# Own-feature term of the GNN layer (W product, bias) moved from the closing output loop into the main body loop, with its semaphores between ACT, PE and DVE redrawn

A Trainium2 kernel in raw Bass, reviewed for correctness before it was run.

## The reference

~~~python
import numpy as np
import jax
import jax.numpy as jnp
def _softmax(x, axis=-1):
    return jax.nn.softmax(x, axis=axis)
def _gelu(x):
    return jax.nn.gelu(x, approximate=True)
def _silu(x):
    return jax.nn.silu(x)
def _sigmoid(x):
    return jax.nn.sigmoid(x)
def _layernorm(x, axis=-1, eps=1e-05):
    m = jnp.mean(x, axis=axis, keepdims=True)
    v = jnp.var(x, axis=axis, keepdims=True)
    return (x - m) / jnp.sqrt(v + eps)
def _scatter_add(tgt, idx, src, axis=0):
    return tgt.at[idx].add(src)
def _segment_sum(src, seg, n):
    return jax.ops.segment_sum(src, seg, n)
kernel_name = 'mk_gnn_preln_d1_gnn_r8_f1d2cb'
def setup_inputs(seed: int=0):
    np.random.seed(seed)
    _w = jnp.asarray
    def _rec_inputs():
        import jax
        import jax.numpy as jnp
        _gk = jax.random.key(seed)
        x = -0.000202 + 1 * jax.random.normal(jax.random.fold_in(_gk, 1), (6250, 128), jnp.float32)
        src = jax.random.randint(jax.random.fold_in(_gk, 2), (100000,), 0, 6250, jnp.int32)
        dst = jax.random.randint(jax.random.fold_in(_gk, 3), (100000,), 0, 6250, jnp.int32)
        _o = jnp.argsort(dst, stable=True)
        src = src[_o]
        dst = dst[_o]
        edge_attr_128 = -8.16379e-05 + 0.999858 * jax.random.normal(jax.random.fold_in(_gk, 12), (100000, 128), jnp.float32)
        return (x, src, dst, edge_attr_128)
    x, src, dst, edge_attr_128 = _rec_inputs()
    def _L0_gnn_setup():
        import jax, jax.numpy as jnp
        import numpy as np
        N_NODES = 6250
        N_EDGES = 100000
        NODE_DIM = 128
        EDGE_DIM = 128
        OUT_FEATS = 128
        key = jax.random.key(seed)
        k1, k2, k3, k4, k5, k6 = jax.random.split(key, 6)
        node_features = jax.random.normal(k1, (N_NODES, NODE_DIM), dtype=jnp.float32)
        edge_features = jax.random.normal(k2, (N_EDGES, EDGE_DIM), dtype=jnp.float32)
        src = jax.random.randint(k3, (N_EDGES,), 0, N_NODES, dtype=jnp.int32)
        dst = jax.random.randint(k4, (N_EDGES,), 0, N_NODES, dtype=jnp.int32)
        in_dim = 2 * NODE_DIM + EDGE_DIM
        W = jax.random.normal(k5, (OUT_FEATS, in_dim), dtype=jnp.float32) / np.sqrt(in_dim)
        b = jax.random.normal(k6, (OUT_FEATS,), dtype=jnp.float32) * 0.01
        return {'node_features': node_features, 'edge_features': edge_features, 'src': src, 'dst': dst, 'W': W, 'b': b}
    _L0_gnn_all = _L0_gnn_setup()
    _L0_gnn_in = {k: v for k, v in _L0_gnn_all.items() if k in ('W', 'b')}
    del _L0_gnn_all
    return {'x': x, 'src': src, 'dst': dst, 'edge_attr_128': edge_attr_128, 'L0_gnn_W': _L0_gnn_in['W'], 'L0_gnn_b': _L0_gnn_in['b']}
def reference(x, src, dst, edge_attr_128, L0_gnn_W, L0_gnn_b):
    import jax
    import jax.numpy as jnp
    def _L0_gnn_ref(node_features, edge_features, src, dst, W, b):
        import jax, jax.numpy as jnp
        import numpy as np
        N_NODES = 6250
        N_EDGES = 100000
        NODE_DIM = 128
        EDGE_DIM = 128
        OUT_FEATS = 128
        agg_src = jax.ops.segment_sum(node_features[src], dst, num_segments=N_NODES)
        agg_edge = jax.ops.segment_sum(edge_features, dst, num_segments=N_NODES)
        h = jnp.concatenate([node_features, agg_src, agg_edge], axis=1)
        h = h @ W.T + b
        return jax.nn.relu(h)
    h = jnp.maximum(_layernorm(x, axis=-1), 0.0)
    x = x + _L0_gnn_ref(h, edge_attr_128, src, dst, L0_gnn_W, L0_gnn_b)
    return x
_drawn_inputs = setup_inputs
def setup_inputs(seed=0):
    import zlib
    import numpy as np
    out = dict(_drawn_inputs(seed))
    spreads = {}
    factors = {'L0_gnn_b': 25.993}
    for name, (base, spread) in spreads.items():
        noise = np.random.default_rng([zlib.crc32(name.encode()), seed]).standard_normal(out[name].shape)
        drawn = base * np.exp(spread * noise) if base else spread * noise
        out[name] = jnp.asarray(drawn.astype(out[name].dtype))
    for name, factor in factors.items():
        out[name] = (out[name] * factor).astype(out[name].dtype)
    return out
~~~

## The kernel before

This version passed the check below.

Parts that the change does not touch are left out, as marked.

~~~python
from contextlib import ExitStack
import concourse.bass as bass
import concourse.mybir as mybir
FP32, BF16, FP16, I32 = mybir.dt.float32, mybir.dt.bfloat16, mybir.dt.float16, mybir.dt.int32
ALU = mybir.AluOpType
ACT = mybir.ActivationFunctionType
AX = mybir.AxisListType
ds = bass.ds
P = 128
N, E, F = 6250, 100000, 128
EPS = 1e-5
NT = -(-N // P)
NLAST = N - (NT - 1) * P
CH = 7
NCH = NT // CH
assert NT == NCH * CH
J = 5
SUB = P * J
ROW = 2 * SUB
TPR = ROW // P
ROWS = E // ROW
TAIL0 = ROWS * ROW
TJ = 2
TP = (E - TAIL0) // TJ
ROWP = ROWS + 2
STEPS = 2
RPS = 3
GRPS = RPS - 1
SPS = 2 * RPS
RPB, SPB = STEPS * RPS, STEPS * SPS
GPB = STEPS * GRPS
GSLOTS = 2 * GRPS
BODIES = ROWS // RPB
assert ROWS == BODIES * RPB
CPB = STEPS * TPR
APS = SPS + TPR
WIN = 64
CW = 13
WMID, CMID = (WIN - 1) / 2, (CW - 1) / 2
HI = 50
HALF = HI // 2 * CW
PARTS = 3
SLOTS = 3
HOTS = SPS
HOTS_AHEAD = 4
SPLITS = 4
CHOTS = TPR
EARLY = 4
TURN = 4
assert TURN * BODIES >= NT and RPB % SLOTS == 0 and SPB % HOTS == 0
GW = 448
GWINS = -(-N // GW)
GP, GJ = 125, 5
GSTEPS = E // (GP * GJ)
GPARTS = [(v, min(v + 5, GWINS)) for v in range(0, GWINS, 5)]
assert 5 * GSTEPS * GJ * 16 < 2 ** 16
assert GSTEPS * GP * GJ == E
ACCW = max(GW * GWINS, N + WIN)
FB = 4
def gnn_program(nc, x, src, dst, edge, W, b, out):
    nc.disable_value_cache = True
    ctx = ExitStack()
    with ctx:
        def sb(name, shape, dt):
            return ctx.enter_context(nc.sbuf_tensor(name, shape, dt))
        def sem(name):
            return ctx.enter_context(nc.semaphore(name))
        h_dram = nc.dram_tensor("h_table", [N, PARTS * F], BF16, kind="Internal").ap()
# ... lines 69 to 88 left out
        w_in = sb("w_in", [P, 3 * F], FP32)
        wt = sb("wt", [P, 3, F], FP32)
        b_all = sb("b_all", [P, F], FP32)
        eps = sb("eps", [P, 1], FP32)
        stats = sb("stats", [P, NT, 6], FP32)
# ... lines 94 to 115 left out
        splits = gathered[:, :, :, :].rearrange("p k j f -> p (k j f)").bitcast(FP32)[:, 0:SPLITS * CH * F].rearrange(
            "p (k t f) -> p k t f", k=SPLITS, f=F)
        dst_f, src_f, lo_f = (edge_rows[0:ROWS, k, :, :].rearrange("p b n -> p (b n)") for k in range(3))
        dst_i, src_i, lo_i = (v.bitcast(I32) for v in (dst_f, src_f, lo_f))
        count_ps = ctx.enter_context(nc.psum_tensor("count_ps", [P, 4, 512], FP32))
        win_ps = ctx.enter_context(nc.psum_tensor("win_ps", [P, 2, 512], FP32))
        apply_ps = ctx.enter_context(nc.psum_tensor("apply_ps", [P, 512], FP32))
        turn_ps = ctx.enter_context(nc.psum_tensor("turn_ps", [P, 512], FP32))
        x_in = [sem(f"x_in{c}") for c in range(NCH)]
        w_ld, ids_in, small_in = sem("w_ld"), sem("ids_in"), sem("small_in")
        zero_tail, consts = sem("zero_tail"), sem("consts")
        iota_done, eye = sem("iota_done"), sem("eye")
        mv_ready, std_ready, scale_ready, h_ready = (sem(n) for n in ("mv_ready", "std_ready", "scale_ready", "h_ready"))
        hi_ready, res_ready, mid_ready, parts_ready = (sem(n) for n in ("hi_ready", "res_ready", "mid_ready", "parts_ready"))
        staged_ready, turned, turn_copied = sem("staged_ready"), sem("turned"), sem("turn_copied")
        h_stored = sem("h_stored")
        dve_step, pool_step = sem("dve_step"), sem("pool_step")
        dst_rel, src_ready, outside_ready = sem("dst_rel"), sem("src_ready"), sem("outside_ready")
        ids_ready, ids_t, ids_copied = sem("ids_ready"), sem("ids_t"), sem("ids_copied")
        wt_ps, wt_ready = sem("wt_ps"), sem("wt_ready")
        flag_ps, flag_ready = sem("flag_ps"), sem("flag_ready")
        acc_zero = sem("acc_zero")
        edges_in = [sem(f"edges_in{k}") for k in range(SLOTS)]
        idx_in = [sem(f"idx_in{k}") for k in range(GPB)]
        rows_in = [sem(f"rows_in{k}") for k in range(GSLOTS)]
        hot_ready, subs_done = sem("hot_ready"), sem("subs_done")
        chot_ready, counted, counts_ready = sem("chot_ready"), sem("counted"), sem("counts_ready")
        applied, acc_step = sem("applied"), sem("acc_step")
        gathers_begun = sem("gathers_begun")
        tail_in, tail_gathered, tail_hot_ready = sem("tail_in"), sem("tail_gathered"), sem("tail_hot_ready")
        tail_done, sums_ready = sem("tail_done"), sem("sums_ready")
# ... lines 147 to 151 left out
        x_back = [sem(f"x_back{c}") for c in range(2)]
        last_done, last_sum, last_out, out_ready, stored = (sem(n) for n in ("last_done", "last_sum", "last_out", "out_ready", "stored"))
        def in_use(r):
            return P if r < NT - 1 else NLAST
        def x_tiles(v, t0, t1):
            return v[t0 * P:t1 * P, :].rearrange("(t p) f -> p t f", p=P)
        g_edges = edge_rows[0:GP, 0, 0, :]
        g_gathered = gathered[0:GP, 0, :, :]
# ... lines 160 to 164 left out
        g_hots_bf = hot_code[0:GP, :, :].rearrange("p c w -> p (c w)")[:, 0:GJ * GW].rearrange("p (j w) -> p j w", j=GJ)
        g_iota_i, g_zero = (gathered[:, k, :, :].rearrange("p j f -> p (j f)")[:, 0:2 * GW].bitcast(I32 if k == 1 else FP32)
                            for k in (1, 2))
        g_zero = g_zero[0:1, :]
# ... lines 169 to 175 left out
        def _(sp):
            for c in range(NCH):
                if c < NCH - 1:
                    sp.dma_start(h[:, c * CH:(c + 1) * CH, :], x_tiles(x, c * CH, (c + 1) * CH)).then_inc(x_in[c], 16)
                else:
                    sp.dma_start(h[:, c * CH:NT - 1, :], x_tiles(x, c * CH, NT - 1)).then_inc(x_in[c], 16)
                    sp.wait_ge(zero_tail, 1)
                    sp.dma_start(h[0:NLAST, NT - 1, :], x[(NT - 1) * P:N, :]).then_inc(x_in[c], 16)
            for c in range(NCH):
                sp.wait_ge(parts_ready, c + 1)
                t1 = min((c + 1) * CH, NT - 1)
                sp.dma_start(h_dram[c * CH * P:t1 * P, :].rearrange("(t p) n -> p t n", p=P),
                             parts[:, c * CH:t1, :, :].rearrange("p t a f -> p t (a f)")).then_inc(h_stored, 16)
            sp.dma_start(h_dram[(NT - 1) * P:N, :], parts[0:NLAST, NT - 1, :, :].rearrange("p a f -> p (a f)")).then_inc(h_stored, 16)
            sp.wait_ge(flag_ready, 1)
            sp.wait_ge(ids_t, 6)
            general = sp.value_load(flag[0:1, 0:1], min_val=0, max_val=1)
            with sp.If(general):
                def load(step, n, g_in):
                    e0 = sp.snap(step * (GP * GJ))
                    sp.wait_ge(g_step, n + 1)
                    sp.dma_start(g_edges, edge[ds(e0, GP * GJ), :].rearrange("(p j) f -> p (j f)", j=GJ)).then_inc(g_in, 16)
                    sp.dma_start(g_idx, src[ds(e0, GP * GJ)].rearrange("(p j) -> p j", j=GJ)).then_inc(g_in, 16)
                    sp.dma_start(g_dst_i, dst[ds(e0, GP * GJ)].rearrange("(p j) -> p j", j=GJ)).then_inc(g_in, 16)
                for k, (v0, v1) in enumerate(GPARTS):
                    with sp.Fori(v0, v1) as v:
                        with sp.Fori(0, GSTEPS) as step:
                            load(step, v * GSTEPS + step, g_in[k])
            with sp.Else():
# ... lines 205 to 212 left out
                with sp.Fori(0, BODIES) as i:
                    for r in range(RPB):
                        row = sp.snap(i * RPB + r)
                        sp.wait_ge(subs_done, i * SPB + 2 * (r - SLOTS + 1) + SPB)
                        rows = edge[ds(row * ROW, ROW), :].rearrange("(b p j) f -> p b (j f)", b=2, j=J)
                        sp.dma_start(edge_rows[:, r % SLOTS, :, :], rows).then_inc(edges_in[r % SLOTS], 16)
                        if gathered_rows((r + SLOTS) % RPB)[0]:
                            load_indices((row + SLOTS) % ROWS, (r + SLOTS) % RPB)
                for r in ahead:
                    sp.wait_ge(idx_in[gathered_rows(r)[1]], 16 * (BODIES + 1))
            sp.wait_ge(sums_ready, 1)
            half = NT // 2
# ... lines 225 to 227 left out
            for g, (t0, t1) in enumerate(groups):
                sp.wait_ge(out_ready, g + 1)
                if t1 < NT:
                    sp.dma_start(x_tiles(out, t0, t1), h[:, t0:t1, :]).then_inc(stored, 16)
                else:
                    assert t1 - t0 == 1
                    sp.dma_start(out[t0 * P:N, :], h[0:NLAST, t0, :]).then_inc(stored, 16)
            sp.wait_ge(stored, 16 * len(groups))
        @block.gpsimd
        def _(pool):
# ... lines 238 to 242 left out
            pool.wait_ge(iota_done, 1)
            pool.tensor_scalar(iota_h[:, :], iota_i, -CMID, None, ALU.add).then_inc(iota_done, 1)
            pool.tensor_scalar(iota_f[:, :], iota_i[:, 0:WIN], -WMID, None, ALU.add).then_inc(iota_done, 1)
            pool.memset(acc[:, 0, :], 0.0).then_inc(acc_zero, 1)
            subs, tiles = (dst_f.rearrange("r (s n) -> r s n", n=n) for n in (SUB, P))
            pool.wait_ge(ids_in, 32)
            pool.tensor_copy(dst_f, dst_i).then_inc(pool_step, 1)
            pool.wait_ge(pool_step, 1)
            pool.tensor_scalar(first_sub[:, :], subs[:, :, 0], WMID, None, ALU.add).then_inc(pool_step, 1)
            pool.tensor_scalar(first_tile[:, :], tiles[:, :, 0], CMID, None, ALU.add).then_inc(pool_step, 1)
            pool.wait_ge(pool_step, 3)
            pool.tensor_tensor(rel_sub.rearrange("r (s n) -> r s n", n=SUB), subs,
                               first_sub[:, :].unsqueeze(2).to_broadcast([ROWS, 2, SUB]), ALU.subtract).then_inc(dst_rel, 1)
            pool.wait_ge(dst_rel, 1)
            pool.tensor_tensor(tiles, tiles, first_tile[:, :].unsqueeze(2).to_broadcast([ROWS, TPR, P]), ALU.subtract
                               ).then_inc(dst_rel, 1)
            pool.wait_ge(dst_rel, 2)
            pool.wait_ge(src_ready, 1)
            pool.tensor_tensor(src_f, src_f, dst_f, ALU.add).then_inc(ids_ready, 1)
            for c in range(NCH):
                tiles = slice(c * CH, (c + 1) * CH)
# ... lines 264 to 266 left out
                if c == 0:
                    pool.memset(acc[:, 1, :], 0.0).then_inc(acc_zero, 1)
            pool.wait_ge(flag_ready, 1)
            pool.wait_ge(h_stored, 16 * (NCH + 1))
# ... lines 271 to 284 left out
            with pool.Else():
                with pool.Fori(0, BODIES) as i:
                    for k in range(GPB):
                        pool.wait_ge(idx_in[k], (i + 1) * 16)
                        pool.sem_inc(gathers_begun, 1)
                        for b in range(2):
                            slot = (2 * k + b) % GSLOTS
                            n = k // GRPS * SPS + 2 * (k % GRPS + 1) + b
                            pool.wait_ge(subs_done, i * SPB + (n - SPS + 1 + SPB))
                            pool.sem_inc(gathers_begun, 1)
                            for j in range(J):
                                pool.indirect_dma_start(
# ... lines 297 to 304 left out
        def _(act):
            act.dma_start(dst_i, dst[0:TAIL0].rearrange("(r n) -> r n", n=ROW)).then_inc(ids_in, 16)
            act.dma_start(src_i, src[0:TAIL0].rearrange("(r n) -> r n", n=ROW)).then_inc(ids_in, 16)
            act.dma_start(w_in[:, :], W[:, :]).then_inc(w_ld, 16)
            act.dma_start(b_all[:, :], b.rearrange("(a n) -> a n", a=1).to_broadcast([P, F])).then_inc(w_ld, 16)
            act.dma_start(tail_dst[:, :], dst[TAIL0:E].rearrange("(p j) -> p j", j=TJ)).then_inc(small_in, 16)
            act.dma_start(tail_idx[:, :], src[TAIL0:E].rearrange("(p j) -> p j", j=TJ)).then_inc(small_in, 16)
            act.dma_start(tail_first[:, :], dst[TAIL0:TAIL0 + 1].rearrange("(a n) -> a n", a=1).to_broadcast([TP, 1])).then_inc(small_in, 16)
            act.dma_start(tile_base[:, :], dst[0:TAIL0].rearrange("(a s n) -> a s n", a=1, n=P)[:, :, 0],
                          allow_slow_non_contiguous=True).then_inc(small_in, 16)
            act.wait_ge(consts, 1)
            def root(c):
# ... lines 317 to 319 left out
            def second_part(c):
                act.wait_ge(res_ready, c + 1)
                act.copy(parts[:, c * CH:(c + 1) * CH, 1, :], splits[:, c % SPLITS]).then_inc(mid_ready, 1)
            root(0)
            for c in range(NCH):
# ... lines 325 to 330 left out
                act.wait_ge(h_ready, c + 1)
                act.copy(parts[:, c * CH:(c + 1) * CH, 0, :], h[:, c * CH:(c + 1) * CH, :]).then_inc(hi_ready, 1)
                if c > 0:
                    second_part(c - 1)
            second_part(NCH - 1)
            act.wait_ge(wt_ps, 1)
            act.copy(wt[:, :, :], win_ps[:, 0, 0:3 * F].rearrange("p (k f) -> p k f", k=3)).then_inc(wt_ready, 1)
            for n, arr in enumerate((rel_t, rel_t, code_t, code_t, lo_t, lo_t)):
                act.wait_ge(ids_t, n + 1)
                o = arr[:, 0:ROWS * TPR].rearrange("p (r c) -> p c r", c=TPR)[:, (n % 2) * J:(n % 2) * J + J, :]
                act.copy(o, count_ps[:, n % 4, 0:J * ROWS].rearrange("p (c r) -> p c r", r=ROWS)).then_inc(ids_copied, 1)
            act.wait_ge(parts_ready, NCH)
            act.wait_ge(flag_ready, 1)
            general = act.value_load(flag[0:1, 0:1], min_val=0, max_val=1)
            def stage(i):
                act.wait_ge(turned, i + 1)
                act.copy(staged[:, :, :], h[:, ds(i * TURN, TURN), :]).then_inc(staged_ready, 1)
            def copy_turned(i):
                act.wait_ge(turned, i + 2)
                act.copy(h[:, ds(i * TURN, TURN), :], turn_ps[:, :].rearrange("p (t f) -> p t f", f=F)).then_inc(turn_copied, 1)
            with act.If(general):
                with act.Fori(0, BODIES) as i:
                    stage(i)
                    copy_turned(i)
            with act.Else():
                def copy_counts(i, q, c):
                    act.wait_ge(counted, i * CPB + (q * TPR + c + 1 + CHOTS))
                    act.copy(counts[:, :, c, :].rearrange("p (a q) w -> p a q w", a=2),
                             count_ps[:, 2 * (c % 2):2 * (c % 2) + 2, 0:HALF].rearrange("p a (q w) -> p a q w", w=CW)
                             ).then_inc(counts_ready, 1)
                for c in range(EARLY):
                    copy_counts(0, 0, c)
                with act.Fori(0, BODIES) as i:
                    for q in range(STEPS):
                        for c in range(EARLY, TPR):
                            copy_counts(i, q, c)
                        act.wait_ge(applied, i * STEPS + (q + 2))
                        for c in range(EARLY):
                            copy_counts(i, q + 1, c)
                        if q == 0:
                            stage(i)
                    copy_turned(i)
        @block.vector
        def _(dve):
            steps = 0
            def link(instruction):
                nonlocal steps
                steps += 1
                instruction.then_inc(dve_step, 1)
                dve.wait_ge(dve_step, steps)
            dve.memset(h[:, NT - 1:, :], 0.0).then_inc(zero_tail, 1)
            dve.memset(eps[:, :], EPS).then_inc(consts, 1)
            dve.memset(outside[:, :], -1.0)
            dve.memset(code_t[:, ROWS * TPR:], 0.0)
            dve.memset(lo_t[:, ROWS * TPR:], 0.0)
            link(dve.memset(rel_t[:, ROWS * TPR:], 0.0))
            def moments(c):
                dve.wait_ge(x_in[c], 16 if c < NCH - 1 else 32)
                for t in range(c * CH, (c + 1) * CH):
                    last = dve.bn_stats(stats[:, t, :], h[:, t, :])
# ... lines 391 to 403 left out
            def floats():
                dve.tensor_scalar(lo_f, lo_i, -CMID, None, ALU.add)
                link(dve.tensor_scalar(src_f, src_i, CW / P, CMID * CW / P, ALU.mult, ALU.subtract))
            def high():
                dve.scalar_tensor_tensor(out=src_f, in0=lo_f, scalar=-CW / P, in1=src_f, op0=ALU.mult, op1=ALU.add
                                         ).then_inc(src_ready, 1)
            def far_sub():
                dve.wait_ge(dst_rel, 2)
                dve.tensor_reduce(worst[0:ROWS, 0:1], rel_sub, AX.X, ALU.max, apply_absolute_value=True)
            def far_tile():
                link(dve.tensor_reduce(worst[0:ROWS, 1:2], dst_f, AX.X, ALU.max, apply_absolute_value=True))
                link(dve.scalar_tensor_tensor(out=outside[0:ROWS, 0:1], in0=worst[0:ROWS, 0:1], scalar=WMID - CMID,
                                              in1=worst[0:ROWS, 1:2], op0=ALU.subtract, op1=ALU.max))
            def far_tail():
# ... lines 418 to 420 left out
                link(dve.tensor_scalar(tail_rel[:, :], tail_rel[:, :], tail_first_f[:, 0:1], WMID, ALU.subtract, ALU.subtract))
                link(dve.tensor_reduce(worst[0:TP, 0:1], tail_rel[:, :], AX.X, ALU.max, apply_absolute_value=True))
                dve.tensor_scalar(outside[0:TP, 1:2], worst[0:TP, 0:1], WMID - CMID, None, ALU.subtract).then_inc(outside_ready, 1)
            def residue(c):
# ... lines 425 to 434 left out
                scales(c)
                if c < len(between):
                    between[c]()
                if c > 0:
                    residue(c - 1)
            residue(NCH - 1)
            dve.wait_ge(flag_ps, 1)
            link(dve.tensor_reduce(flag_f[:, :], turn_ps[0:1, 0:2 * P], AX.X, ALU.max))
            link(dve.tensor_scalar(flag_f[:, :], flag_f[:, :], CMID + 0.25, None, ALU.is_gt))
            dve.tensor_copy(flag[:, :], flag_f[:, :]).then_inc(flag_ready, 1)
            dve.wait_ge(flag_ready, 1)
            dve.wait_ge(acc_zero, 2)
            dve.wait_ge(iota_done, 3)
            dve.wait_ge(ids_copied, 6)
            general = dve.value_load(flag[0:1, 0:1], min_val=0, max_val=1)
            with dve.If(general):
                dve.wait_ge(g_iota, 2)
                dve.tensor_copy(g_iota_f, g_iota_i).then_inc(g_dve, 1)
                dve.wait_ge(g_dve, 1)
                for k, (v0, v1) in enumerate(GPARTS):
                    with dve.Fori(v0, v1) as v:
                        with dve.Fori(0, GSTEPS) as step:
                            n = v * GSTEPS + step
                            dve.wait_ge(g_in[k], (n - v0 * GSTEPS + 1) * 48)
                            dve.wait_ge(g_step, n + 1)
                            dve.tensor_copy(g_dst, g_dst_i).then_inc(g_dve, 1)
                            dve.wait_ge(g_dve, n + v + 2)
                            for j in range(GJ):
                                dve.tensor_scalar(g_hots[:, j, :], g_iota_f[0:GP, :], g_dst[:, j:j + 1], None, ALU.is_equal)
                                last = dve.tensor_scalar(g_hots_bf[:, j, :], g_iota_f[0:GP, :], g_dst[:, j:j + 1], None, ALU.is_equal)
                            last.then_inc(g_hot, 1)
                        dve.wait_ge(g_closed, v + 1)
                        dve.tensor_copy(acc[:, :, ds(v * GW, GW)], win_ps[:, :, 0:GW]).then_inc(g_saved, 1)
                        dve.tensor_scalar(g_iota_f, g_iota_f, float(GW), None, ALU.add).then_inc(g_dve, 1)
                        dve.wait_ge(g_dve, (v + 1) * (GSTEPS + 1) + 1)
                dve.wait_ge(g_saved, GWINS + 1)
                dve.sem_inc(sums_ready, 1)
            with dve.Else():
                def sub_hot(n, s):
                    dve.wait_ge(subs_done, n + (SPB - HOTS + 1))
                    rel = rel_t[:, ds(n * J, J)].unsqueeze(2).to_broadcast([P, J, WIN])
                    places = iota_f[:, :].unsqueeze(1).to_broadcast([P, J, WIN])
                    last = dve.tensor_tensor(hot[:, s % SPS, :, :], rel, places, ALU.is_equal)
                    if s % SPS >= 2:
                        last = dve.tensor_tensor(hot_bf[:, s % SPS - 2, :, :], rel, places, ALU.is_equal)
                    last.then_inc(hot_ready, 1)
                def count_hot(i, q, c):
                    t = i * (RPB * TPR) + (q * RPS * TPR + c)
                    dve.wait_ge(counted, i * CPB + (q * TPR + c + 1))
                    dve.tensor_scalar(hot_lo[:, c, :], iota_h[:, 0:P], lo_t[:, ds(t, 1)], None, ALU.is_equal)
                    dve.tensor_scalar(hot_code[:, c, :], iota_h[:, :], code_t[:, ds(t, 1)], None, ALU.is_equal
                                      ).then_inc(chot_ready, 1)
                def bases(ap):
# ... lines 488 to 490 left out
                def add_sub(i, q, s, n, base):
                    dve.wait_ge(subs_done, i * SPB + (q * SPS + s + SPB + 1))
                    dve.wait_ge(acc_step, i * (STEPS * APS) + ((q + 1) * APS + n))
                    k = 2 if s >= 2 else 1
                    o = acc[:, 0:k, ds(base, WIN)]
                    dve.tensor_tensor(o, o, win_ps[:, s % 2, 0:k * WIN].rearrange("p (k w) -> p k w", k=k), ALU.add
                                      ).then_inc(acc_step, 1)
                def add_tile(i, q, c, n, base):
                    if c == 0:
                        dve.wait_ge(applied, i * STEPS + q + 2)
                    o = acc[:, 1, ds(base, CW)]
                    dve.wait_ge(acc_step, i * (STEPS * APS) + ((q + 1) * APS + n))
                    dve.tensor_tensor(o, o, apply_ps[:, c * CW:(c + 1) * CW], ALU.add).then_inc(acc_step, 1)
                dve.sem_inc(acc_step, APS)
                for s in range(HOTS_AHEAD):
                    sub_hot(s, s)
                for c in range(TPR):
                    count_hot(0, 0, c)
                with dve.Fori(0, BODIES) as i:
                    for q in range(STEPS):
                        s0 = q * SPS
                        first = bases(tile_base[0:1, ds((i * SPB + s0) * J, SPS * J)].rearrange("a (s j) -> a s j", j=J)[:, :, 0])
                        for s in range(HOTS_AHEAD, SPS):
                            sub_hot(i * SPB + (s0 + s), s0 + s)
                        for s in range(4):
                            add_sub(i, q, s, s, first[s])
                        for c in range(TPR):
                            count_hot(i, q + 1, c)
                        for s in range(SPS, SPS + HOTS_AHEAD):
                            sub_hot(i * SPB + (s0 + s), s0 + s)
                        tiles = bases(tile_base[0:1, ds((i * RPB + q * RPS) * TPR, TPR)])
                        half = TPR // 2
                        for k in range(2):
                            for c in range(k * half, (k + 1) * half):
                                add_tile(i, q, c, 4 + k + c, tiles[c])
                            add_sub(i, q, 4 + k, 4 + (k + 1) * half + k, first[4 + k])
                for v in (tail_hot, tail_hot_bf):
                    dve.tensor_tensor(v[:, :, :], tail_rel[:, :].unsqueeze(2).to_broadcast([TP, TJ, WIN]),
                                      iota_f[0:TP, :].unsqueeze(1).to_broadcast([TP, TJ, WIN]), ALU.is_equal).then_inc(tail_hot_ready, 1)
                base = dve.value_load(tail_first[0:1, 0:1], min_val=0, max_val=N - 1)
                dve.wait_ge(tail_done, 1)
                dve.wait_ge(acc_step, (BODIES * STEPS + 1) * APS)
                o = acc[:, :, ds(base, WIN)]
                dve.tensor_tensor(o, o, win_ps[:, 0, 0:2 * WIN].rearrange("p (k w) -> p k w", k=2), ALU.add).then_inc(sums_ready, 1)
            for g, (t0, t1) in enumerate(groups):
                w = (t1 - t0) * F
                rows = in_use(t1 - 1)
                if g == 0:
                    dve.wait_ge(x_back[0], 16)
                if t1 > NT // 2:
                    dve.wait_ge(x_back[1], 32)
                dve.wait_ge(last_done, g + 1)
                hg = h[0:rows, t0:t1, :]
                dve.tensor_tensor(hg, count_ps[0:rows, g % 4, 0:w].rearrange("p (t f) -> p t f", f=F),
                                  b_all[0:rows, :].unsqueeze(1).to_broadcast([rows, t1 - t0, F]), ALU.add).then_inc(last_sum, 1)
                dve.wait_ge(last_sum, g + 1)
                dve.scalar_tensor_tensor(out=hg, in0=hg, scalar=0.0, in1=x_again[0:rows, t0:t1, :],
                                         op0=ALU.max, op1=ALU.add).then_inc(out_ready, 1)
        @block.tensor
        def _(pe):
            pe.wait_ge(eye, 2)
            pe.wait_ge(w_ld, 32)
            for k in range(3):
                last = pe.transpose(win_ps[:, 0, k * F:(k + 1) * F], w_in[:, k * F:(k + 1) * F], ident[:, :])
            last.then_inc(wt_ps, 1)
            def ids_out(n, c):
                return count_ps[:, n % 4, c * ROWS:(c + 1) * ROWS]
            eye_r = ident[0:ROWS, 0:ROWS]
            pe.wait_ge(dst_rel, 1)
            for q in range(2):
# ... lines 561 to 565 left out
            for n, arr in ((2, src_f), (3, src_f), (4, lo_f), (5, lo_f)):
                if n >= 4:
                    pe.wait_ge(ids_copied, n - 3)
                for c in range(J):
                    at = (n % 2) * J + c
                    last = pe.transpose(ids_out(n, c), arr[:, at * P:(at + 1) * P], eye_r)
                last.then_inc(ids_t, 1)
            pe.wait_ge(outside_ready, 1)
            for k in range(2):
                last = pe.transpose(turn_ps[0:1, k * P:(k + 1) * P], outside[:, k:k + 1], ident[:, :])
            last.then_inc(flag_ps, 1)
            pe.wait_ge(wt_ready, 1)
            pe.wait_ge(ids_copied, 6)
            def turn(i):
                pe.wait_ge(staged_ready, i + 1)
                pe.wait_ge(turn_copied, i + 1)
                for k in range(TURN):
                    last = pe.transpose(turn_ps[:, k * P:(k + 1) * P], staged[:, k, :], ident[:, :])
                last.then_inc(turned, 1)
            pe.wait_ge(flag_ready, 1)
            general = pe.value_load(flag[0:1, 0:1], min_val=0, max_val=1)
            pe.sem_inc(turn_copied, 1)
            pe.sem_inc(turned, 1)
            with pe.If(general):
                pe.wait_ge(parts_ready, NCH)
                with pe.Fori(0, BODIES) as i:
                    turn(i)
                pe.wait_ge(g_iota, 2)
                pe.sem_inc(g_step, 1)
                def products(m, n, g_in, g_rows):
                    pe.wait_ge(g_in, 48 * (m + 1))
                    pe.wait_ge(g_rows, 16 * GJ * (m + 1))
                    pe.wait_ge(g_hot, n + 1)
                    for j in range(GJ):
                        pe.matmul(win_ps[:, 0, 0:GW], g_edges[:, j * F:(j + 1) * F], g_hots[:, j, :], start=False, stop=False)
                        for m in range(PARTS):
                            last = pe.matmul(win_ps[:, 1, 0:GW], g_gathered[:, j, m * F:(m + 1) * F], g_hots_bf[:, j, :],
                                             start=False, stop=False)
                    last.then_inc(g_step, 1)
                pe.sem_inc(g_saved, 1)
                for part, (v0, v1) in enumerate(GPARTS):
                    with pe.Fori(v0, v1) as v:
                        pe.wait_ge(g_saved, v + 1)
                        for k in range(2):
                            pe.matmul(win_ps[:, k, 0:GW], g_zero[:, 0:P], g_zero[:, :], start=True, stop=False)
                        with pe.Fori(0, GSTEPS) as step:
                            n = v * GSTEPS + step
                            products(n - v0 * GSTEPS, n, g_in[part], g_rows[part])
                        for k in range(2):
                            last = pe.matmul(win_ps[:, k, 0:GW], g_zero[:, 0:P], g_zero[:, :], start=False, stop=True)
                        last.then_inc(g_closed, 1)
            with pe.Else():
                pe.sem_inc(subs_done, SPB)
                pe.sem_inc(counted, CHOTS)
                pe.sem_inc(applied, 1)
                pe.sem_inc(counts_ready, 2)
                def sub_block(i, q, s):
                    r, n = q * RPS + s // 2, q * SPS + s
                    if s % 2 == 0:
                        pe.wait_ge(edges_in[r % SLOTS], i * (RPB // SLOTS * 16) + (r // SLOTS + 1) * 16)
                    pe.wait_ge(hot_ready, i * SPB + (n + 1))
                    pe.wait_ge(acc_step, i * (STEPS * APS) + (adds_through(n - 2) + APS))
                    for j in range(J):
                        last = pe.matmul(win_ps[:, n % 2, 0:WIN], edge_rows[:, r % SLOTS, s % 2, j * F:(j + 1) * F],
                                         hot[:, n % HOTS, j, :], start=j == 0, stop=j == J - 1)
                    if s >= 2:
                        k = s - 2
                        pe.wait_ge(rows_in[k], i * (STEPS * 16 * J) + (q + 1) * 16 * J)
                        for m in range(J * PARTS):
                            j, part = m // PARTS, m % PARTS
# ... lines 636 to 638 left out
                def count(i, q, c):
                    pe.wait_ge(chot_ready, i * CPB + (q * TPR + c + 1))
                    pe.wait_ge(counts_ready, i * CPB + (q * TPR + c + 1))
                    for k in range(2):
                        last = pe.matmul(count_ps[:, 2 * (c % 2) + k, 0:HALF], hot_lo[:, c, :],
                                         hot_code[:, c, k * HALF:(k + 1) * HALF], start=True, stop=True)
                    last.then_inc(counted, 1)
                def apply(i, q):
                    pe.wait_ge(counts_ready, i * CPB + (q + 1) * TPR + 2)
                    pe.wait_ge(parts_ready, NCH)
                    pe.wait_ge(acc_step, i * (STEPS * APS) + (adds_through(q * SPS - 1) + APS))
                    for m in range(NT * PARTS):
                        last = pe.matmul(apply_ps[:, 0:TPR * CW], parts[:, m // PARTS, m % PARTS, :],
                                         counts[:, m // PARTS, :, :].rearrange("p t w -> p (t w)"),
                                         start=m == 0, stop=m == NT * PARTS - 1)
                    last.then_inc(applied, 1)
                for c in range(EARLY):
                    count(0, 0, c)
                with pe.Fori(0, BODIES) as i:
                    for q in range(STEPS):
                        for s, (c0, c1) in enumerate(((4, 6), (6, 8), (8, 9), (9, 10))):
                            for c in range(c0, c1):
                                count(i, q, c)
                            sub_block(i, q, s)
                        apply(i, q)
                        if q == STEPS - 1:
                            turn(i)
                        for s in (4, 5):
                            for c in (2 * s - 8, 2 * s - 7):
                                count(i, q + 1, c)
                            sub_block(i, q, s)
                pe.wait_ge(tail_hot_ready, 2)
                pe.wait_ge(tail_in, 16)
                pe.wait_ge(tail_gathered, 16 * TJ)
                for j in range(TJ):
                    pe.matmul(win_ps[:, 0, 0:WIN], tail_edges[:, j * F:(j + 1) * F], tail_hot[:, j, :], start=j == 0, stop=j == TJ - 1)
                for m in range(TJ * PARTS):
                    j, part = m // PARTS, m % PARTS
                    last = pe.matmul(win_ps[:, 0, WIN:2 * WIN], tail_rows[:, j, part * F:(part + 1) * F], tail_hot_bf[:, j, :],
                                     start=m == 0, stop=m == TJ * PARTS - 1)
                last.then_inc(tail_done, 1)
            pe.wait_ge(sums_ready, 1)
            pe.wait_ge(turn_copied, BODIES + 1)
            for g, (t0, t1) in enumerate(groups):
                if g >= 4:
                    pe.wait_ge(last_sum, g - 3)
                for t in range(t0, t1):
                    rows = in_use(t)
                    o = count_ps[0:rows, g % 4, (t - t0) * F:(t - t0 + 1) * F]
                    pe.matmul(o, h[:, t, 0:rows], wt[:, 0, :], start=True, stop=False)
                    pe.matmul(o, acc[:, 0, t * P:t * P + rows], wt[:, 2, :], start=False, stop=False)
                    last = pe.matmul(o, acc[:, 1, t * P:t * P + rows], wt[:, 1, :], start=False, stop=True)
                last.then_inc(last_done, 1)
def adds_through(n):
    q, s = n // SPS, n % SPS
    return q * APS + (s + 1 if s < 4 else s + 1 + (s - 3) * (TPR // 2))
_INS = ["x", "src", "dst", "edge_attr_128", "L0_gnn_W", "L0_gnn_b"]
def kernel(**inputs):
    import numpy as np
    from concourse import bacc
    from concourse.bass_utils import run_bass_kernel_spmd
    nc = bacc.Bacc("TRN2", target_bir_lowering=False, num_devices=1)
    arrays, args = {}, []
    for name in _INS:
        a = np.ascontiguousarray(inputs[name])
        arrays[name] = a
        args.append(nc.dram_tensor(name, a.shape, mybir.dt.from_np(a.dtype), kind="ExternalInput").ap())
    out = nc.dram_tensor("out", (N, F), FP32, kind="ExternalOutput").ap()
# ... lines 707 to 709 left out
~~~

## The change

The closing loop used to multiply the transposed node features by the first block of W and add the bias for every output tile. The change does this work during the 13 bodies, four tiles at a time. ACT stages `h`, PE transposes it, ACT copies the transpose back into `staged`, PE multiplies by `wt[:, 0, :]`, and DVE writes the product plus `b_all` into `h`. The closing loop is left with two matmuls per tile and an addition to `h`, so the serial end of the kernel gets shorter.

~~~diff
--- before.py
+++ after.py
@@ -127,8 +127,9 @@
         iota_done, eye = sem("iota_done"), sem("eye")
         mv_ready, std_ready, scale_ready, h_ready = (sem(n) for n in ("mv_ready", "std_ready", "scale_ready", "h_ready"))
         hi_ready, res_ready, mid_ready, parts_ready = (sem(n) for n in ("hi_ready", "res_ready", "mid_ready", "parts_ready"))
         staged_ready, turned, turn_copied = sem("staged_ready"), sem("turned"), sem("turn_copied")
+        own_done, own_ready = sem("own_done"), sem("own_ready")
         h_stored = sem("h_stored")
         dve_step, pool_step = sem("dve_step"), sem("pool_step")
         dst_rel, src_ready, outside_ready = sem("dst_rel"), sem("src_ready"), sem("outside_ready")
         ids_ready, ids_t, ids_copied = sem("ids_ready"), sem("ids_t"), sem("ids_copied")
@@ -342,13 +343,13 @@
             act.wait_ge(parts_ready, NCH)
             act.wait_ge(flag_ready, 1)
             general = act.value_load(flag[0:1, 0:1], min_val=0, max_val=1)
             def stage(i):
-                act.wait_ge(turned, i + 1)
+                act.wait_ge(own_done, i + 1)
                 act.copy(staged[:, :, :], h[:, ds(i * TURN, TURN), :]).then_inc(staged_ready, 1)
             def copy_turned(i):
-                act.wait_ge(turned, i + 2)
-                act.copy(h[:, ds(i * TURN, TURN), :], turn_ps[:, :].rearrange("p (t f) -> p t f", f=F)).then_inc(turn_copied, 1)
+                act.wait_ge(turned, i + 1)
+                act.copy(staged[:, :, :], turn_ps[:, :].rearrange("p (t f) -> p t f", f=F)).then_inc(turn_copied, 1)
             with act.If(general):
                 with act.Fori(0, BODIES) as i:
                     stage(i)
                     copy_turned(i)
@@ -360,17 +361,17 @@
                              ).then_inc(counts_ready, 1)
                 for c in range(EARLY):
                     copy_counts(0, 0, c)
                 with act.Fori(0, BODIES) as i:
+                    stage(i)
                     for q in range(STEPS):
                         for c in range(EARLY, TPR):
                             copy_counts(i, q, c)
                         act.wait_ge(applied, i * STEPS + (q + 2))
                         for c in range(EARLY):
                             copy_counts(i, q + 1, c)
                         if q == 0:
-                            stage(i)
-                    copy_turned(i)
+                            copy_turned(i)
         @block.vector
         def _(dve):
             steps = 0
             def link(instruction):
@@ -446,9 +447,15 @@
             dve.wait_ge(acc_zero, 2)
             dve.wait_ge(iota_done, 3)
             dve.wait_ge(ids_copied, 6)
             general = dve.value_load(flag[0:1, 0:1], min_val=0, max_val=1)
+            def own_term(i):
+                dve.wait_ge(own_done, i + 2)
+                dve.tensor_tensor(h[:, ds(i * TURN, TURN), :], turn_ps[:, :].rearrange("p (t f) -> p t f", f=F),
+                                  b_all[:, :].unsqueeze(1).to_broadcast([P, TURN, F]), ALU.add).then_inc(own_ready, 1)
             with dve.If(general):
+                with dve.Fori(0, BODIES) as i:
+                    own_term(i)
                 dve.wait_ge(g_iota, 2)
                 dve.tensor_copy(g_iota_f, g_iota_i).then_inc(g_dve, 1)
                 dve.wait_ge(g_dve, 1)
                 for k, (v0, v1) in enumerate(GPARTS):
@@ -523,16 +530,18 @@
                         for k in range(2):
                             for c in range(k * half, (k + 1) * half):
                                 add_tile(i, q, c, 4 + k + c, tiles[c])
                             add_sub(i, q, 4 + k, 4 + (k + 1) * half + k, first[4 + k])
+                    own_term(i)
                 for v in (tail_hot, tail_hot_bf):
                     dve.tensor_tensor(v[:, :, :], tail_rel[:, :].unsqueeze(2).to_broadcast([TP, TJ, WIN]),
                                       iota_f[0:TP, :].unsqueeze(1).to_broadcast([TP, TJ, WIN]), ALU.is_equal).then_inc(tail_hot_ready, 1)
                 base = dve.value_load(tail_first[0:1, 0:1], min_val=0, max_val=N - 1)
                 dve.wait_ge(tail_done, 1)
                 dve.wait_ge(acc_step, (BODIES * STEPS + 1) * APS)
                 o = acc[:, :, ds(base, WIN)]
                 dve.tensor_tensor(o, o, win_ps[:, 0, 0:2 * WIN].rearrange("p (k w) -> p k w", k=2), ALU.add).then_inc(sums_ready, 1)
+            dve.wait_ge(own_ready, BODIES + 1)
             for g, (t0, t1) in enumerate(groups):
                 w = (t1 - t0) * F
                 rows = in_use(t1 - 1)
                 if g == 0:
@@ -540,10 +549,10 @@
                 if t1 > NT // 2:
                     dve.wait_ge(x_back[1], 32)
                 dve.wait_ge(last_done, g + 1)
                 hg = h[0:rows, t0:t1, :]
-                dve.tensor_tensor(hg, count_ps[0:rows, g % 4, 0:w].rearrange("p (t f) -> p t f", f=F),
-                                  b_all[0:rows, :].unsqueeze(1).to_broadcast([rows, t1 - t0, F]), ALU.add).then_inc(last_sum, 1)
+                dve.tensor_tensor(hg, hg, count_ps[0:rows, g % 4, 0:w].rearrange("p (t f) -> p t f", f=F), ALU.add
+                                  ).then_inc(last_sum, 1)
                 dve.wait_ge(last_sum, g + 1)
                 dve.scalar_tensor_tensor(out=hg, in0=hg, scalar=0.0, in1=x_again[0:rows, t0:t1, :],
                                          op0=ALU.max, op1=ALU.add).then_inc(out_ready, 1)
         @block.tensor
@@ -577,20 +586,26 @@
             pe.wait_ge(wt_ready, 1)
             pe.wait_ge(ids_copied, 6)
             def turn(i):
                 pe.wait_ge(staged_ready, i + 1)
-                pe.wait_ge(turn_copied, i + 1)
+                pe.wait_ge(own_ready, i + 1)
                 for k in range(TURN):
                     last = pe.transpose(turn_ps[:, k * P:(k + 1) * P], staged[:, k, :], ident[:, :])
                 last.then_inc(turned, 1)
+            def own_product(i):
+                pe.wait_ge(turn_copied, i + 1)
+                for k in range(TURN):
+                    last = pe.matmul(turn_ps[:, k * P:(k + 1) * P], staged[:, k, :], wt[:, 0, :], start=True, stop=True)
+                last.then_inc(own_done, 1)
             pe.wait_ge(flag_ready, 1)
             general = pe.value_load(flag[0:1, 0:1], min_val=0, max_val=1)
-            pe.sem_inc(turn_copied, 1)
-            pe.sem_inc(turned, 1)
+            pe.sem_inc(own_done, 1)
+            pe.sem_inc(own_ready, 1)
             with pe.If(general):
                 pe.wait_ge(parts_ready, NCH)
                 with pe.Fori(0, BODIES) as i:
                     turn(i)
+                    own_product(i)
                 pe.wait_ge(g_iota, 2)
                 pe.sem_inc(g_step, 1)
                 def products(m, n, g_in, g_rows):
                     pe.wait_ge(g_in, 48 * (m + 1))
@@ -660,10 +675,12 @@
                             for c in range(c0, c1):
                                 count(i, q, c)
                             sub_block(i, q, s)
                         apply(i, q)
-                        if q == STEPS - 1:
+                        if q == 0:
                             turn(i)
+                        else:
+                            own_product(i)
                         for s in (4, 5):
                             for c in (2 * s - 8, 2 * s - 7):
                                 count(i, q + 1, c)
                             sub_block(i, q, s)
@@ -677,17 +694,15 @@
                     last = pe.matmul(win_ps[:, 0, WIN:2 * WIN], tail_rows[:, j, part * F:(part + 1) * F], tail_hot_bf[:, j, :],
                                      start=m == 0, stop=m == TJ * PARTS - 1)
                 last.then_inc(tail_done, 1)
             pe.wait_ge(sums_ready, 1)
-            pe.wait_ge(turn_copied, BODIES + 1)
             for g, (t0, t1) in enumerate(groups):
                 if g >= 4:
                     pe.wait_ge(last_sum, g - 3)
                 for t in range(t0, t1):
                     rows = in_use(t)
                     o = count_ps[0:rows, g % 4, (t - t0) * F:(t - t0 + 1) * F]
-                    pe.matmul(o, h[:, t, 0:rows], wt[:, 0, :], start=True, stop=False)
-                    pe.matmul(o, acc[:, 0, t * P:t * P + rows], wt[:, 2, :], start=False, stop=False)
+                    pe.matmul(o, acc[:, 0, t * P:t * P + rows], wt[:, 2, :], start=True, stop=False)
                     last = pe.matmul(o, acc[:, 1, t * P:t * P + rows], wt[:, 1, :], start=False, stop=True)
                 last.then_inc(last_done, 1)
 def adds_through(n):
     q, s = n // SPS, n % SPS
~~~

## The check

The check is the build for the chip, then a run in the instruction-level simulator with its race detector on. The run must end, and the outputs must be finite and agree with the reference within bounds. The ways it can end:

A. it passes
B. a data race: two accesses to the same memory (SBUF, PSUM or DRAM) that nothing orders, a PSUM bank conflict among them
C. a semaphore race: a wait that different increments can meet, or an increment or clear that is not ordered with a wait and can change what the wait sees
D. deadlock or hang: instructions wait on each other for ever, whether the build finds the cycle, the simulator stops, or the run times out
E. NaN or inf turns up in an output or on the way
F. wrong values: finite, but they differ from the reference by more than the check allows
G. a read of memory that was never written or still holds another tile's data, or an access out of bounds
H. the build refuses the kernel: no space, an operand or instruction that the hardware rules do not allow, or a check of the builder such as low-precision accumulation
I. the chip stops the program with an error

## The review, before the run

Constants: NT = 49, BODIES = 13, STEPS = 2, TPR = 10, CPB = 20, TURN = 4 (52 tiles), EARLY = 4, HALF = 325.

**`turn_ps`.** `turn(i)` writes it. ACT reads it after `turned >= i+1`. `own_product(i)` overwrites it after `turn_copied >= i+1`. DVE reads it after `own_done >= i+2`. `turn(i+1)` waits for `own_ready >= i+2`. Every change of owner is ordered, so the bank has no collision. The four `start=True` matmuls use disjoint columns and nothing accumulates across them, so clearing the written-bits is harmless.

**`staged`.** `stage(i)` waits `own_done >= i+1`, `copy_turned(i)` waits for the transposes, and `stage(i+1)` waits for the product. Safe.

**Counts.** `own_done` and `own_ready` each start at 1 from PE and reach 14. `dve.wait_ge(own_ready, BODIES + 1)` asks for 14. `turned` and `turn_copied` lose their initial increment, and the wait of `copy_turned` on `turned` is lowered to `i + 1`. No increment can satisfy the wrong wait.

**Deadlock.** In the Else branch, `stage(i)` needs `own_product(i-1)`. That precedes the early counts that ACT has just copied. `own_product(i)` follows `apply(i, 1)`, and `copy_turned(i)` comes at the end of ACT's q = 0. `own_term(i)` comes after `add_sub` of the last sub-block, and `turn(i+1)` comes after the next body's first apply. No cycle. The general branch alternates the same five steps and also ends.

**`h`, `b_all`, `wt`.** DVE overwrites tile group i only after ACT's read of it, through staged_ready, turned, turn_copied and own_done. ACT had waited `parts_ready` for all chunks. `b_all` reaches DVE through PE's `w_ld` wait. `wt` is covered by `wt_ready`.

**Layout and numerics.** `staged` holds features by nodes, so `staged.T @ wt0` gives nodes by outputs, matching `hg`. The padding rows hold zeros plus bias and are not stored. The sum is regrouped in fp32. `own_term` has only one PSUM input.

**`count_ps`, the least trusted place.** The closing loop writes banks 0 to 3 through `count_ps[0:rows, g % 4, ...]`. ACT's last readers of those banks are the surplus copies `copy_counts(12, 2, c)` for c = 0..3. Their numbers in the stream are 260 to 263.

PE's `count` runs up to two ahead of the copies, because of `pe.sem_inc(counts_ready, 2)`. The last one, n = 263, waits `counts_ready >= 264`, which covers copies 0 to 261 only. `apply(12, 1)` waits for 262, which covers copies up to 259. Copies 262 (banks 0 and 1) and 263 (banks 2 and 3) are therefore not covered by any `counts_ready` wait on PE.

The old code covered them with `pe.wait_ge(turn_copied, BODIES + 1)`. `copy_turned(12)` came after those copies in ACT's program order, so the wait also protected `count_ps`. The change deletes that wait, and `copy_turned` now sits in q = 0, ahead of the last copies.

Other paths to PE were searched. `sums_ready` comes from DVE, which waits on `tail_done`, `acc_step` and `own_done`, none of which follows those ACT copies. The tail waits concern DVE's hot tiles, loads and gathers. ACT's last `staged_ready` and `turn_copied` increments precede the copies. ACT raises only `counts_ready` after them, and nobody waits for its final values.

So the closing matmul of g = 0 into bank 0, columns 0 to 511, is unordered with ACT's read of bank 0, columns 0 to 324. Banks 1 to 3 have the same gap. In time the copies should finish long before, during the last sub-blocks and the tail, so the values would probably be right. A detector that follows ordering rather than timing will report it. The Trainium skill's PSUM page also requires semaphore protection between a TensorE write and a ScalarE read of one bank and quadrant.

Chances: A 12%, B 80%, C 2%, D 2%, E 0.5%, F 1.5%, G 1%, H 0.7%, I 0.3%.

Forecast: B

## The result

The version failed with a data race.

~~~text
PsumBankConflict: PSUM bank conflict (core 0): PE WRITE(count_ps) and the earlier Activation READ(count_ps) both use PSUM bank 0, partitions 0-31, and nothing orders them: the earlier instruction is Activation instruction #374 and engine PE is only synchronized with Activation instructions through #373. Two engines may not access one 2048-byte PSUM bank within the same 32-partition quadrant at the same time, reads included and whether or not their bytes overlap (here partitions 0-127 on Activation and 0-127 on PE): the bank is one single-ported RAM per partition and the hardware does not arbitrate. On trn2 the NEFF runs to completion and NRT reports TRAINIUM_NC_ERROR_TYPE_PSUM_COLLISION (NRT_EXEC_COMPLETED_WITH_ERR, code 1004), a colliding read can return corrupted data and a colliding Activation or DVE write is mostly dropped; measured for every pairing of a PE write, an Activation read or write and a DVE read or write in one block, clean across quadrants and across banks. Order the two with a semaphore wait, or put them on different banks. (neuron-cc's scheduler fences such pairs, in a pass concourse does not run; Tile serializes the accesses to each PSUM bank.)
Prior Instruction I-1073 : ACT TensorCopy wait:S[counted]>=R[Activation_tmp_1070] out=[dt.bfloat16@counts_set+26:[[6500, 128], [130, 50], [1, 13]]] in=[dt.float32@count_ps_set:[[2048, 128], [512, 2], [1, 325]]]  update:S[counts_ready]++1
Current Instruction I-4377 :  PE Matmult wait:S[sums_ready]>=1 out=[dt.float32@count_ps_set:[[2048, 128], [1, 128]]] in=[dt.float32@wt_set+256:[[384, 128], [1, 128]], dt.float32@acc_set:[[12628, 128], [1, 128]]] start_tensor_calc=True stop_tensor_calc=False tile_size=(128, 128) tile_position=(0, 0) 
~~~

## The repair

A later version passed the same check. Against the failing version:

~~~diff
--- before.py
+++ after.py
@@ -678,18 +678,19 @@
                         apply(i, q)
                         if q == 0:
                             turn(i)
                         else:
                             own_product(i)
                         for s in (4, 5):
                             for c in (2 * s - 8, 2 * s - 7):
                                 count(i, q + 1, c)
                             sub_block(i, q, s)
+                pe.wait_ge(counts_ready, BODIES * CPB + EARLY + 2)
                 pe.wait_ge(tail_hot_ready, 2)
                 pe.wait_ge(tail_in, 16)
                 pe.wait_ge(tail_gathered, 16 * TJ)
                 for j in range(TJ):
                     pe.matmul(win_ps[:, 0, 0:WIN], tail_edges[:, j * F:(j + 1) * F], tail_hot[:, j, :], start=j == 0, stop=j == TJ - 1)
                 for m in range(TJ * PARTS):
                     j, part = m // PARTS, m % PARTS
                     last = pe.matmul(win_ps[:, 0, WIN:2 * WIN], tail_rows[:, j, part * F:(part + 1) * F], tail_hot_bf[:, j, :],
                                      start=m == 0, stop=m == TJ * PARTS - 1)
~~~

## Why

**Cause.** The closing output loop writes all four banks of `count_ps` through `count_ps[0:rows, g % 4, ...]`. In the main loop ACT reads the same banks in `copy_counts`, two banks per copy. Before the change, PE entered the closing loop behind `pe.wait_ge(turn_copied, BODIES + 1)`. That semaphore started at 1, so 14 was reached only by `copy_turned(12)`, which then stood at the end of ACT's body, after every `copy_counts`. The wait guarded `h`, which the old closing matmul read, but it also ordered the last reads of `count_ps`.

The change undoes this twice. It moves `copy_turned(i)` to `if q == 0:`, ahead of the second step's copies, and it deletes the wait.

**Arithmetic.** ACT makes 4 + 13 × 20 = 264 copies, numbered 0 to 263. The last four come from `copy_counts(i, q + 1, c)` with i = 12, q = 1 and c = 0 to 3. They are the head start for a fourteenth body that does not exist, so no `apply` waits for them, and no `count` waits for the last two.

PE's last wait on `counts_ready` is in `count(12, 2, 3)`: 240 + 20 + 3 + 1 = 264. PE itself gave 2 increments at the start, so 262 copies, 0 to 261, are covered. The last remaining wait on `turn_copied`, in `own_product(12)`, covers only copies up to 253. `sums_ready` comes from DVE, and no line shown makes DVE wait for the later copies.

**The message.** The prior instruction writes `counts_set+26`, which is 2 × 13, so c = 2. It reads two banks from offset 0, which are banks 0 and 1. That fits copy 262, the first one uncovered. "only synchronized with Activation instructions through #373" agrees with copy 261 being the last covered one.

The current instruction reads `wt_set+256`, which is `wt[:, 2, :]`. It writes the start of bank 0 with `start_tensor_calc=True` and waits only on `S[sums_ready]>=1`. It is the first closing matmul, t = 0. The 128 columns it writes matter little, since the conflict is judged by bank and quadrant.

**Repair.** The one added line, `pe.wait_ge(counts_ready, BODIES * CPB + EARLY + 2)`, asks for 260 + 4 + 2 = 266. That is every copy plus PE's own two increments, so copies 262 and 263 are finished before PE goes on. All four banks are then free. This is a real ordering and not a silencing of the check.

It cannot block. Copy 263 needs `counted >= 274`, and PE's 264 counts on top of the initial 10 reach 274 before the new wait. ACT's last wait on `applied` is for 27, which is 1 + 26. The line stands in the Else branch only. In the general branch ACT's shown reads of `count_ps` are the six id copies, and PE waits for those with `pe.wait_ge(ids_copied, 6)`.

**Not settled.** The tool reports only bank 0. The gap on banks 1 to 3 follows from the same count but was not reported. The run shown does not tell how far apart in time the two accesses are.

## On a chip

The Trainium skill's page "PSUM — Partial Sum Buffer" says that a TensorE write and a ScalarE read overlapping in one bank and quadrant raise `PSUM_COLLISION` with status 1004 and can give the reader wrong data, so the fault is real if the two ever meet. By the code, PE still has sub-block and tail work and a wait on DVE in between, so an overlap looks unlikely. No shown line uses the late copies' results, so the harm would be the error status more than the output; none of this was run on a chip.

## The review in hindsight

The review found the fault and chose the right letter. The deciding step was to ask what else the deleted line had been ordering: "`copy_turned(12)` came after those copies in ACT's program order, so the wait also protected `count_ps`." It had already counted PE's remaining waits, "which covers copies 0 to 261 only". The tool's boundary between #373 and #374, with c = 2 in the printed access pattern, agrees with that count. It also searched the indirect route through `sums_ready` before concluding.

One detail is loose. "the closing matmul of g = 0 into bank 0, columns 0 to 511" gives a whole bank's width to one instruction. Each matmul writes F = 128 columns, and the reported one writes the first 128. The conclusion does not depend on this.

## What to carry to other kernels

When a change removes a wait or moves the increment that feeds it, list everything the incrementing engine did before that increment in program order, because the wait may guard buffers its name does not mention. In a software pipeline that runs ahead, check the surplus work of the last trip separately: the waits that cover it in the steady state may belong to a next trip that never comes. Before a PSUM bank gets a new use, find the place of its last read among all the increments of the reader's semaphore, reads of other banks included, and compare that place with the largest value the writing engine has waited for, with initial increments subtracted. Judge which accesses share memory by bank and quadrant, as the Trainium skill's PSUM page asks.
